# A change to a kernel

A Trainium2 kernel in raw Bass for eight cores. Each change is traced through the code before it is run; then its result is given, and at the end why.

## The inputs

From the reference program:

~~~python
kernel_name = 'mk_seq_preln_d1_jaxref_2048_a7bc33'
def setup_inputs(seed: int = 0):
    np.random.seed(seed)
    _w = jnp.asarray
    def _L0_attn_setup():
        import jax, jax.numpy as jnp
        import numpy as np
        import math
        B, T, D = (2, 2048, 2048)
        H, G, DQ, DV = (16, 4, 128, 128)
        REP = H // G
        ROPE_THETA = 10000.0
        def _rope(x):
            t = x.shape[2]
            inv_freq = 1.0 / ROPE_THETA ** (jnp.arange(0, DQ, 2, dtype=jnp.float32) / DQ)
            freqs = jnp.arange(t, dtype=jnp.float32)[:, None] * inv_freq[None, :]
            freqs = jnp.repeat(freqs, 2, axis=-1)
            cos, sin = (jnp.cos(freqs), jnp.sin(freqs))
            x2 = x.reshape(*x.shape[:-1], DQ // 2, 2)
            rot = jnp.stack([-x2[..., 1], x2[..., 0]], axis=-1).reshape(x.shape)
            return x * cos + rot * sin
        def _alibi(t):
            slopes = 2.0 ** (-jnp.arange(1, H + 1, dtype=jnp.float32) * 8.0 / H)
            pos = jnp.arange(t, dtype=jnp.float32)
            diff = jnp.abs(pos[:, None] - pos[None, :])
            return -diff[None, :, :] * slopes[:, None, None]
        key = jax.random.key(seed)
        ks = jax.random.split(key, 5)
        s = 0.02
        return {'hidden_states': jax.random.normal(ks[0], (B, T, D), jnp.float32), 'Wq': jax.random.normal(ks[1], (D, H * DQ), jnp.float32) * s, 'Wk': jax.random.normal(ks[2], (D, G * DQ), jnp.float32) * s, 'Wv': jax.random.normal(ks[3], (D, G * DV), jnp.float32) * s, 'Wo': jax.random.normal(ks[4], (H * DV, D), jnp.float32) * s, 'bo': jnp.zeros((D,), jnp.float32)}
    _L0_attn_in = _L0_attn_setup()
    def _L0_ffn_setup():
        import jax, jax.numpy as jnp
        import numpy as np
        GROUP_SIZE = 64
        def ternary_quant(w_fp32, g=GROUP_SIZE):
            w = w_fp32.astype(jnp.bfloat16)
            w_g = w.reshape(-1, g)
            scale = jnp.clip(jnp.mean(jnp.abs(w_g), axis=-1, keepdims=True), 1e-08, None)
            q = jnp.clip(jnp.round(w_g / scale), -1, 1)
            w_hat = (q * scale).reshape(w.shape)
            return w + jax.lax.stop_gradient(w_hat - w)
        def rms_norm(x):
            eps = jnp.finfo(x.dtype).eps.astype(jnp.float32)
            xf = x.astype(jnp.float32)
            inv = jax.lax.rsqrt(jnp.mean(xf * xf, axis=-1, keepdims=True) + eps)
            return (xf * inv).astype(x.dtype)
        key = jax.random.key(seed)
        k1, k2, k3 = jax.random.split(key, 3)
        B, S, D = (2, 2048, 2048)
        H = 4 * D
        x = jax.random.normal(k1, (B, S, D), dtype=jnp.float32).astype(jnp.bfloat16)
        w_gate_up = jax.random.normal(k2, (2 * H, D), dtype=jnp.float32) * 0.02
        w_proj = jax.random.normal(k3, (D, H), dtype=jnp.float32) * 0.02
        return {'x': x, 'w_gate_up': w_gate_up, 'w_proj': w_proj}
    _L0_ffn_in = _L0_ffn_setup()
    _d = {
        "L0_attn_hidden_states": _L0_attn_in["hidden_states"],
        "L0_attn_Wq": _L0_attn_in["Wq"],
        "L0_attn_Wk": _L0_attn_in["Wk"],
        "L0_attn_Wv": _L0_attn_in["Wv"],
        "L0_attn_Wo": _L0_attn_in["Wo"],
        "L0_attn_bo": _L0_attn_in["bo"],
        "L0_ffn_w_gate_up": _L0_ffn_in["w_gate_up"],
        "L0_ffn_w_proj": _L0_ffn_in["w_proj"],
    }
    _x0 = _d["L0_attn_hidden_states"]
    _d["L0_attn_hidden_states"] = jax.random.normal(jax.random.fold_in(jax.random.key(seed), 1), (2, 4096, 2048), dtype=_x0.dtype)
    del _x0
    return _d
~~~

## The kernel

This version passes the check below. Parts that the changes do not touch are left out, as marked.

~~~python
import numpy as np
import ml_dtypes
from contextlib import ExitStack
import concourse.bass as bass
import concourse.mybir as mybir
F32 = mybir.dt.float32
BF16 = mybir.dt.bfloat16
AF = mybir.ActivationFunctionType
ALU = mybir.AluOpType
AX = mybir.AxisListType
BF = ml_dtypes.bfloat16
SOFTCAP = 30.0
ROPE_THETA = 10000.0
LN_EPS = 1e-5
RMS_EPS = float(np.finfo(np.float32).eps)
SCALE_MIN = float(np.float32(BF(1e-8)))
T, D, H, G, HFF = 4096, 2048, 16, 4, 8192
DC = D // 128
NT, NCH = T // 128, T // 512
ORDER = (2, 0, 3, 4, 1, 5, 6, 7)
NSTEP = 144
NSLOT = 8
OWN = 128 * NSLOT
GW = G * 128
REP = H // G
# ... lines 26 to 28 left out
NBLK = NB1 + DC * 4
BASE = 16512
KB = 1024
CS = 1.0 / (SOFTCAP * float(np.sqrt(128.0)))
SLOPES = [float(np.float32(2.0) ** np.float32(-(h + 1) * 8.0 / H)) for h in range(H)]
def tiles_of(lane):
    return [lane + 4 * k for k in range(8)] + [t for t in range(NT) if t % 4 != lane]
def quad(b):
    return (b, 8 + 3 * b, 9 + 3 * b, 10 + 3 * b)
def wo_dc(n):
    return n if n < DC else 2 * DC - 1 - n
def wo_slot(n):
    return n % 6 if n < DC else (wo_slot(2 * DC - 1 - n) if n < DC + 6 else wo_slot(n - 6))
def wo_loaded(n):
    return n < DC or n >= DC + 6
def wo_count(n):
    return sum(1 for k in range(n + 1) if wo_loaded(k) and wo_slot(k) == wo_slot(n))
GROUPS = ([(blk, tc) for tc in range(2) for blk in range(4)]
          + [(blk, tc) for blk in range(4, NB1) for tc in range(2)])
def done(blk):
    if blk < 4:
        return 5 + blk
    return 2 * blk + 2 if blk < NB1 else 2 * NB1 + blk - NB1 + 1
def gate_count(blk, tc):
    return blk + 1 + tc if blk >= 4 else 2 * tc + blk // 2 + 1
def up_count(blk, tc):
    return blk + tc if blk >= 5 else 2 * tc + blk // 2 + 1
def chunk_items(ci, kinds):
    return [(kind, ci, i) for kind in kinds for i in range(4)]
ITEMS = (chunk_items(0, "TK") + chunk_items(1, "TK") + chunk_items(0, "V") + chunk_items(1, "V")
# ... lines 59 to 61 left out
NPRE = 28
NFRONT = 4
SHARE = [4, 4, 4, 12]
# ... lines 65 to 67 left out
STEPS = [(k, g, b) for k in range(NSLOT) for g in range(G) for b in range(k + 1)]
def place(item):
    return ITEMS.index(item)
def ended(item):
    return sum(1 for it in ITEMS[:place(item) + 1] if it[0] != "T")
def roped(item):
    return sum(1 for it in ITEMS[:place(item)] if it[0] in "KQ")
def valued(item):
    return sum(1 for it in ITEMS[:place(item)] if it[0] == "V")
def queried(item):
    return sum(1 for it in ITEMS[:place(item)] if it[0] == "Q")
def first_bank(item):
    return sum(2 if it[0] == "T" else 1 for it in ITEMS[:place(item)])
BANK_USE = [(it, j) for it in ITEMS for j in range(2 if it[0] == "T" else 1)]
def step_items(n):
    first = NPRE + sum(SHARE[:n])
    return ITEMS[first:first + SHARE[n]]
def diagonals(w):
    return sum(1 for v in range(w + 1) if STEPS[v // 2][0] == STEPS[v // 2][2])
def half_items(w):
    items = step_items(w // 2)
    cut = (len(items) + 1) // 2
    return items[cut:] if w % 2 else items[:cut]
def last_rotation(ci):
    return ("Q", ci, H - 1) if ci in (1, 4) else ("K", ci, 3)
def bf16_parts(v):
    v = np.asarray(v, dtype=np.float32)
    hi = v.astype(BF)
    r = v - hi.astype(np.float32)
    mid = r.astype(BF)
    return [hi, mid, (r - mid.astype(np.float32)).astype(BF)]
def x_slot(n):
    return n % 4 if n < 8 else n % 2
def x_count(n):
    return sum(1 for m in range(n + 1) if x_slot(m) == x_slot(n))
def x_before(n):
    return max([m for m in range(n) if x_slot(m) == x_slot(n)], default=-1)
def host_inputs(ins):
# ... lines 106 to 111 left out
    wvt = np.ascontiguousarray(wv.transpose(1, 0, 2)).reshape(128, DC * GW)
    wq = np.asarray(ins["Wq"], dtype=np.float32).reshape(DC, 128, H, 128)[:, :, :, split]
    wqt = np.ascontiguousarray(wq.transpose(2, 1, 0, 3)).reshape(H * 128, DC * 128)
    bo_fm = np.ascontiguousarray(np.asarray(ins["bo"], dtype=np.float32).reshape(128, DC))
    wo = np.asarray(ins["Wo"], dtype=np.float32).reshape(H, 128, 128, DC)
    wot = np.ascontiguousarray(wo.transpose(3, 1, 0, 2)).reshape(DC * 128, H * 128)
    w1 = np.asarray(ins["w_gate_up"], dtype=np.float32).reshape(2, 4, 128, 16, 128, 16)
    w1t = w1.transpose(1, 3, 0, 4, 5, 2).reshape(NB1 * 128, D)
    w2 = np.asarray(ins["w_proj"], dtype=np.float32).reshape(128, DC, 4, 128, 16)
    w2t = w2.transpose(1, 2, 3, 4, 0).reshape(DC * 4 * 128, 2048)
    wt = np.concatenate([w1t, w2t], axis=0)
    p = np.arange(128, dtype=np.int64)
    slope = np.array(SLOPES, dtype=np.float32)
    biasq = np.zeros((4, 32, H, 128), dtype=BF)
    for r, part in enumerate(bf16_parts(slope)):
        biasq[:, r], biasq[:, 3 + r] = part[:, None], part[:, None]
    for r, part in enumerate(bf16_parts(-slope[:, None] * p[None, :].astype(np.float32))):
        biasq[:, 6 + r] = part
    biasq = biasq.reshape(128, H * 128)
    in_maps = []
    for c in range(8):
        b, lane = c // 4, c % 4
        tiles = np.array(tiles_of(lane))
        order = (tiles[:, None] * 128 + p[None, :]).reshape(-1)
        qall = order[:OWN]
        xs = x[b][order, :]
        ang = order.astype(np.float64)[None, :] * inv[:, None]
        cos_fm = np.concatenate([np.cos(ang), np.cos(ang)]).astype(np.float32)
        sin_fm = np.concatenate([np.sin(ang), -np.sin(ang)]).astype(np.float32)
        near = np.array([tiles[t] - tiles[0] for t in quad(0)])
        dist = (128 * near[None, :, None] + p[:, None, None] - p[None, None, :]).reshape(128, 512)
        biask = np.zeros((4, 32, 8, 128), dtype=BF)
        biask[:, 0:3] = (128 * near[:, None] - 512 * np.arange(8)[None, :]).astype(BF)[:, None, :, None]
        biask[:, 3:6] = p.astype(BF)
        biask[:, 6:9] = 1.0
        biask = biask.reshape(128, 1024)
        in_maps.append(dict(
            x_all=xs, wq=wqt, wk=wkt, wv=wvt,
            wo=wot, bo_fm=bo_fm, wt=wt,
            cos_fm=cos_fm, sin_fm=sin_fm,
            ident=np.eye(128, dtype=BF), ones_sq=np.ones((128, 128), dtype=BF),
            blk4=np.kron(np.eye(32, dtype=np.float32), np.ones((4, 4), dtype=np.float32)).astype(BF),
            x_ofm=np.ascontiguousarray(
                xs[:OWN, :].T.reshape(128, DC, OWN).transpose(1, 0, 2)).reshape(D, OWN),
            biask=biask, biasq=biasq, causal=(dist <= 0).astype(BF),
        ))
    return in_maps
def assemble(results):
    out = np.empty((2, T, D), dtype=np.float32)
    for c in range(8):
        b, lane = c // 4, c % 4
        qall = (np.array(tiles_of(lane)[:NSLOT])[:, None] * 128 + np.arange(128)[None, :]).reshape(-1)
        out[b, qall, :] = results[c]["out_fm"].reshape(DC, 128, OWN).transpose(2, 1, 0).reshape(OWN, D)
    return out
SEMS = ("const wk0 wk1 wk2 wk3 wv atab tab xt0 xt1 xt2 xt3 wq0 wq1 wq2 bns bna half vareps rstd lnout ltp levac proj rope vevac "
        "qk tanh expo mask pv cevac dcopy recip ctx "
        "wo0 wo1 wo2 wo3 wo4 wo5 xin0 xin1 xin2 xin3 womm wores x1copy x1sq x1stat s2small s2rs ln2 x1store "
        "raw0 raw1 raw2 raw3 wpart wtot wsc wabs wsgn wmask wmul wq grp gate up sq sqmm "
        "r2small r2ln r2rs x1ld0 x1ld1 oscale oadd out0 out1").split()
class Prog:
    pass
def build():
    nc = bass.Bass("TRN2", target_bir_lowering=False)
    P = Prog()
    P.nc = nc
    top = ExitStack()
    EI, EO = "ExternalInput", "ExternalOutput"
    ap = {}
    for n_, sh, dt_, kd in [
        ("x_all", [T, D], F32, EI),
        ("wq", [H * 128, DC * 128], F32, EI), ("wk", [G * 128, D], F32, EI),
        ("wv", [128, DC * GW], F32, EI), ("wo", [H * 128, D], F32, EI),
        ("bo_fm", [128, DC], F32, EI),
        ("wt", [NBLK * 128, 2048], F32, EI), ("x_ofm", [D, OWN], F32, EI),
        ("cos_fm", [128, T], F32, EI), ("sin_fm", [128, T], F32, EI),
        ("ident", [128, 128], BF16, EI), ("ones_sq", [128, 128], BF16, EI), ("blk4", [128, 128], BF16, EI),
        ("biask", [128, 1024], BF16, EI), ("biasq", [128, H * 128], BF16, EI), ("causal", [128, 512], BF16, EI),
        ("out_fm", [D, OWN], F32, EO),
        ("x1s", [D, OWN], F32, "Internal"),
    ]:
        ap[n_] = nc.dram_tensor(n_, sh, dt_, kind=kd).ap()
    P.ap = ap
    P.s = {s: top.enter_context(nc.semaphore(s)) for s in SEMS}
    P.pq = top.enter_context(nc.psum_tensor("pq4", [128, 2048], F32))
    P.p4 = top.enter_context(nc.psum_tensor("pf4t", [128, 512], F32))
    P.p5 = top.enter_context(nc.psum_tensor("pf5t", [128, 512], F32))
    P.p6 = top.enter_context(nc.psum_tensor("pf6t", [128, 512], F32))
    P.p7 = top.enter_context(nc.psum_tensor("pf7t", [128, 512], F32))
    b = {}
    P.b = b
    def at(off, name, shape, dtype):
        b[name] = nc.alloc_sbuf_tensor_at(name, shape, dtype, offset=BASE + off)
        size = shape[1] * (4 if dtype == F32 else 2)
        end = off + (size + 31) // 32 * 32
        assert BASE + end <= 229344, name
        return end
# ... lines 208 to 228 left out
    o = at(o, "rt2", [128, 512], F32)
    for n_ in ("cos", "sin"):
        o = at(o, n_, [128, 512], F32)
    o = at(o, "biasq_sb", [128, H * 128], BF16)
    assert o <= 169 * KB
# ... lines 234 to 247 left out
    for i in range(6):
        o = at(o, f"wob{i}", [128, H * 128], BF16)
    for n_ in ("smm", "smv", "smr", "tmpw0"):
        o = at(o, n_, [128, 512], F32)
    o = at(o, "x1", [128, DC * OWN], F32)
    assert o <= 169 * KB
    o = 201 * KB
    for i in (0, 1):
        o = at(o, f"x1b{i}", [128, 512], BF16)
        o = at(o, f"x1q{i}", [128, 512], BF16)
    o = at(o, "tmpw1", [128, 512], F32)
    o = 2 * KB
    for i in (0, 1):
        o = at(o, f"wpart{i}", [128, 128], F32)
    for i in range(4):
        o = at(o, f"wsc{i}", [128, 128], BF16)
        o = at(o, f"wth{i}", [128, 128], BF16)
    for i in (0, 1):
        o = at(o, f"sq{i}", [128, OWN], BF16)
    o = at(o, "ln2x", [128, DC * OWN], BF16)
    for i in range(4):
        o = at(o, f"raw{i}", [128, 2048], BF16)
    for i in range(4):
        o = at(o, f"aw{i}", [128, 2048], BF16)
    o = at(o, "hn", [128, NH2 * OWN], BF16)
    o = at(9 * KB, "rbc", [128, OWN], F32)
    for i in (0, 1):
        o = at(o, f"x1l{i}", [128, OWN], F32)
        o = at(o, f"obuf{i}", [128, 512], F32)
    block = top.enter_context(nc.Block())
    block.tensor(lambda e: pe_program(e, P))
    block.scalar(lambda e: act_program(e, P))
    block.vector(lambda e: dve_program(e, P))
    block.gpsimd(lambda e: pool_program(e, P))
    block.sync(lambda e: sp_program(e, P))
    top.close()
    return nc
def pf(P, i, tw=512):
    if i < 4:
        return P.pq[:, i * 512: i * 512 + tw]
    return (P.p4, P.p5, P.p6, P.p7)[i - 4][:, 0:tw]
def own(P, name, dc, tc):
    return P.b[name][:, dc * OWN + tc * 512: dc * OWN + tc * 512 + 512]
def key_tile(P, g, st):
    o = (st // 4) * 2048 + g * 512 + (st % 4) * 128
    return P.b["kfm"][:, o:o + 128]
def value_tile(P, st):
    o = (7 - st // 4) * 2048 + (st % 4) * 512
    return P.b["vtm"][:, o:o + 512]
def q_cols(P, k, g):
    o = k * 2048 + g * 512
    return P.b["qctx"][:, o:o + 512]
def ctx_half(P, hc, tc):
    return P.b["qctx"][:, tc * 8192:(tc + 1) * 8192].rearrange("p (k f) -> p k f", f=2048)[:, :, hc * 128:hc * 128 + 128]
def lnfm(P, ci):
    return P.b["lnfm1" if ci == 0 else "lnfm0"]
def probs(P, w, i):
    return P.b[f"pr{w % 4}"][:, i * 512:(i + 1) * 512]
def chunk(P, k, c):
    return P.b[f"aw{k % 4}"][:, c * 128:(c + 1) * 128]
def sum_bank(P, k):
    return pf(P, (6 if k < 4 else 4) + k % 2)
def pe_program(e, P):
    s, b, pq = P.s, P.b, P.pq
    ident, ones = b["ident_sb"], b["ones_sq_sb"]
    e.wait_ge(s["const"], 64)
    def wait_bank(u):
        if u >= 2:
            (kind, ci, i), j = BANK_USE[u - 2]
            if kind == "T":
                e.wait_ge(s["levac"], 2 * (4 * ci + i) + j + 1)
            elif kind == "V":
                e.wait_ge(s["vevac"], valued((kind, ci, i)) + 1)
            else:
                e.wait_ge(s["rope"], 4 * roped((kind, ci, i)) + 3)
    def project(item):
# ... lines 324 to 337 left out
        bank = pf(P, 6 + u % 2)
        wait_bank(u)
        if kind == "Q":
            n = queried(item)
            e.wait_ge(s[f"wq{n % 3}"], 16 * (n // 3 + 1))
            for dc in range(DC):
                m = e.matmul(bank, b[f"wqh{n % 3}"][:, dc * 128:(dc + 1) * 128], ln[:, dc * 512:(dc + 1) * 512],
# ... lines 345 to 360 left out
    def scores(w):
# ... lines 362 to 367 left out
        for j in range(2):
            r = 32 * (2 * half + j)
            e.matmul(pf(P, 2 * half + j), b["biask_sb"][r:r + 32, (k - bq) * 128:(k - bq + 1) * 128],
                     b["biasq_sb"][r:r + 32, g * 512:(g + 1) * 512], start=True, stop=False)
        e.wait_ge(s["rope"], 4 * roped(("Q", 4 if k >= 4 else 1, 4 * g + 3)) + 4)
        last = max(ORDER.index(st // 4) for st in quad(bq))
        e.wait_ge(s["rope"], 4 * roped(("K", last, g)) + 4)
# ... lines 375 to 378 left out
    def weighted(w):
        n, half = divmod(w, 2)
        k, g, bq = STEPS[n]
        if bq == k:
            e.wait_ge(s["mask"], diagonals(w))
        else:
            e.wait_ge(s["expo"], w + 1)
        if bq == 0 and half == 0 and n:
            e.wait_ge(s["cevac"], 4 * k + g)
            e.wait_ge(s["dcopy"], 4 * k + g)
        last = max(ORDER.index(st // 4) for st in quad(bq))
        e.wait_ge(s["vevac"], valued(("V", last, 3)) + 1)
        first, end = bq == 0 and half == 0, bq == k and half == 1
        for j in range(2):
            e.matmul(P.p4[:], value_tile(P, quad(bq)[2 * half + j])[:, g * 128:(g + 1) * 128], probs(P, w, j),
                     start=first and j == 0, stop=end and j == 1)
        for j in range(2):
            m = e.matmul(P.p5[:], ones[:], probs(P, w, j), start=first and j == 0, stop=end and j == 1)
        m.then_inc(s["pv"], 1)
    for item in ITEMS[:NPRE]:
# ... lines 399 to 401 left out
    for w in range(2 * NSTEP):
        if w < 2 * NFRONT and w % 2 == 0:
            for item in step_items(w // 2):
                project(item)
        if w + 2 < 2 * NSTEP:
            scores(w + 2)
        if w >= 2 * NFRONT:
            for item in half_items(w):
                project(item)
        if w:
            weighted(w - 1)
    weighted(2 * NSTEP - 1)
    e.wait_ge(s["ctx"], 32)
    def block_sum(k):
        e.wait_ge(s["wabs"], k + 1)
        if k == 4:
            e.wait_ge(s["s2small"], 2)
        if k >= 2:
            e.wait_ge(s["wsc"], 2 * (k - 2) + 1)
        for c in range(4):
            m = e.matmul(sum_bank(P, k), b["blk4_sb"][:], b[f"aw{k % 4}"][:, c * 512:(c + 1) * 512],
                         start=(c == 0), stop=(c == 3))
        m.then_inc(s["wtot"], 1)
    def ln2_stat(n):
        tc, dc = divmod(n, DC)
        e.wait_ge(s["x1copy"], n + 1)
        if n == DC:
            e.wait_ge(s["wsc"], 8)
        e.matmul(pf(P, 4 + 2 * tc), b["ones_sq_sb"][:], b[f"x1b{n % 2}"][:], start=(dc == 0), stop=(dc == DC - 1))
        e.wait_ge(s["x1sq"], n + 1)
        e.matmul(pf(P, 5 + 2 * tc), b["ones_sq_sb"][:], b[f"x1q{n % 2}"][:], start=(dc == 0), stop=(dc == DC - 1)
                 ).then_inc(s["x1stat"], 1)
    for n in range(2 * DC):
        tc = n // DC
        wo = b[f"wob{wo_slot(n)}"]
        e.wait_ge(s[f"wo{wo_slot(n)}"], 16 * wo_count(n))
        if n >= 4:
            e.wait_ge(s["wores"], n - 3)
        for hc in range(H):
            m = e.matmul(pf(P, n % 4), wo[:, hc * 128:(hc + 1) * 128], ctx_half(P, hc, tc),
                         start=(hc == 0), stop=(hc == H - 1))
        m.then_inc(s["womm"], 1)
        if n in (5, 8, 11, 14):
            block_sum((n - 5) // 3)
        if n >= 2:
            ln2_stat(n - 2)
    def square_sum(hc):
        e.wait_ge(s["sq"], hc + 1)
        if hc == 0:
            e.wait_ge(s["s2small"], 6)
        for tc in range(2):
            m = e.matmul(pf(P, 6 + tc), b["ones_sq_sb"][:], b[f"sq{hc % 2}"][:, tc * 512: tc * 512 + 512],
                         start=(hc == 0), stop=(hc == NH2 - 1))
        m.then_inc(s["sqmm"], 1)
    for g, (blk, tc) in enumerate(GROUPS):
        if tc == 0 or blk < 4:
            e.wait_ge(s["wq"], blk + 1)
        if g < 4:
            e.wait_ge(s["wores"], 29 + g)
        else:
            pb, pt = GROUPS[g - 4]
            if pb % 2:
                e.wait_ge(s["up"], up_count(pb, pt))
            else:
                e.wait_ge(s["gate"], gate_count(pb, pt))
        for c in range(DC):
            if g == 0 or g == 4:
                e.wait_ge(s["ln2"], 32 * tc + 2 * c + 2)
            m = e.matmul(pf(P, g % 4), chunk(P, blk, c), own(P, "ln2x", c, tc), start=(c == 0), stop=(c == DC - 1))
            if c == (12 if blk < 4 else 4) and tc == 1 and blk >= 1:
                block_sum(blk + 3)
            if c == 8:
                if g == 0:
                    ln2_stat(30)
                    ln2_stat(31)
                if blk >= 4 and blk % 2 == 0 and tc == 0:
                    square_sum(blk // 2 - 2)
        m.then_inc(s["grp"], 1)
    for k in range(NB1, NBLK):
        db, sb = divmod(k - NB1, 4)
        e.wait_ge(s["wq"], k + 1)
        if sb == 0:
            if db == 0:
                e.wait_ge(s["gate"], gate_count(NB1 - 2, 1))
            elif db == 1:
                e.wait_ge(s["up"], up_count(NB1 - 1, 1))
            else:
                e.wait_ge(s["oscale"], 2 * (db - 1))
        for c in range(16):
            hc = 16 * sb + c
            for tc in range(2):
                if db == 0 and c == 15:
                    e.wait_ge(s["up"], up_count(2 * hc + 1, tc))
                m = e.matmul(pf(P, 2 * (db % 2) + tc), chunk(P, k, c), own(P, "hn", hc, tc),
                             start=(hc == 0), stop=(hc == NH2 - 1))
            if c == 7 and k in (NB1, NB1 + 2):
                square_sum(k // 2 - 2)
            if c == 10 and k + 3 < NBLK:
                block_sum(k + 3)
        m.then_inc(s["grp"], 1)
def act_program(e, P):
    s, b = P.s, P.b
    def project(item):
        kind, ci, i = item
        u = first_bank(item)
        if kind == "T":
            n = 4 * ci + i
            if i == 0 and ci >= 2:
                e.wait_ge(s["proj"], ended(item))
            for j in range(2):
                e.wait_ge(s["ltp"], 2 * n + j + 1)
                e.copy(out=lnfm(P, ci)[:].rearrange("p (dc n) -> p dc n", n=512)
                       [:, 8 * j:8 * j + 8, i * 128:(i + 1) * 128],
                       in_=pf(P, 6 + (u + j) % 2).bitcast(BF16).rearrange("p (k n) -> p k n", n=128)
                       ).then_inc(s["levac"], 1)
        elif kind == "V":
            e.wait_ge(s["proj"], ended(item))
            e.activation(out=value_tile(P, 4 * ORDER[ci] + i), in_=pf(P, 6 + u % 2), func=AF.Copy
                         ).then_inc(s["vevac"], 1)
    def leave(n):
        k, g, bq = STEPS[n]
        e.wait_ge(s["pv"], 2 * n + 2)
        e.activation(out=q_cols(P, k, g), in_=P.p4[:], func=AF.Copy).then_inc(s["cevac"], 1)
        if n >= 1:
            e.wait_ge(s["ctx"], 4 * k + g)
        e.activation(out=b["dsb"][:], in_=P.p5[:], func=AF.Copy).then_inc(s["dcopy"], 1)
    for item in ITEMS[:NPRE]:
        project(item)
    def expo(w):
        e.wait_ge(s["tanh"], w + 1)
        if w >= 4:
            e.wait_ge(s["pv"], w - 3)
        e.activation(out=b[f"pr{w % 4}"][:], in_=b[f"u{w % 2}"][:], func=AF.Exp, scale=SOFTCAP).then_inc(s["expo"], 1)
    for w in range(2 * NSTEP):
# ... lines 536 to 539 left out
        e.activation(out=b[f"u{half}"][:], in_=P.pq[:, half * 1024:(half + 1) * 1024], func=AF.Tanh, scale=CS
                     ).then_inc(s["tanh"], 1)
        if w and not (w <= 2 * NFRONT and half == 0):
            expo(w - 1)
        if w < 2 * NFRONT:
# ... lines 545 to 559 left out
    def weight_parts(k):
        e.wait_ge(s[f"raw{k % 4}"], 16 * (k // 4 + 1))
        if k >= 4:
            e.wait_ge(s["grp"], done(k - 4))
        e.activation(out=b[f"aw{k % 4}"][:], in_=b[f"raw{k % 4}"][:], func=AF.Abs).then_inc(s["wabs"], 1)
        e.wait_ge(s["wabs"], k + 1)
        e.activation(out=b[f"raw{k % 4}"][:], in_=b[f"raw{k % 4}"][:], func=AF.Sign).then_inc(s["wsgn"], 1)
    def half_rstd(tc):
        e.wait_ge(s["s2small"], 4 * tc + 4)
        e.activation(out=b["smr"][:], in_=b["smv"][:], func=AF.Ln).then_inc(s["s2rs"], 1)
        e.wait_ge(s["s2rs"], 2 * tc + 1)
        e.activation(out=b["smr"][:], in_=b["smr"][:], func=AF.Exp, scale=-0.5).then_inc(s["s2rs"], 1)
    def square(hc):
        e.wait_ge(s["up"], up_count(2 * hc + 1, 1))
        if hc >= 2:
            e.wait_ge(s["sqmm"], hc - 1)
        e.activation(out=b[f"sq{hc % 2}"][:], in_=b["hn"][:, hc * OWN:(hc + 1) * OWN], func=AF.Square
                     ).then_inc(s["sq"], 1)
    for n in range(2 * DC):
        tc = n // DC
# ... lines 580 to 589 left out
    half_rstd(1)
    for g, (blk, tc) in enumerate(GROUPS):
        if blk % 2 == 0:
            hc = blk // 2
            e.wait_ge(s["grp"], g + 1)
            if hc == 12 and tc == 0:
                e.wait_ge(s["ln2"], 4 * DC)
                e.wait_ge(s["x1store"], 32 * DC)
            e.activation(out=own(P, "hn", hc, tc), in_=pf(P, g % 4), func=AF.Silu).then_inc(s["gate"], 1)
        if tc == 1:
            weight_parts(blk + 4)
            if blk % 2 == 0 and blk >= 2:
                square(blk // 2 - 1)
    for k in range(NB1, NBLK):
        if k == NB1 + 3:
            for tc in range(2):
                rb = b["rbc"][:, tc * 512: tc * 512 + 512]
                e.wait_ge(s["r2small"], tc + 1)
                e.activation(out=rb, in_=rb, func=AF.Ln).then_inc(s["r2ln"], 1)
                e.wait_ge(s["r2ln"], tc + 1)
                e.activation(out=rb, in_=rb, func=AF.Exp, scale=-0.5).then_inc(s["r2rs"], 1)
        if k + 4 < NBLK:
            weight_parts(k + 4)
        if k == NB1:
            square(k // 2 - 1)
def dve_program(e, P):
    s, b = P.s, P.b
    def group_scales(k):
        e.wait_ge(s["wtot"], k + 1)
        e.reduce_sum(b[f"wpart{k % 2}"][:].unsqueeze(2), sum_bank(P, k).rearrange("p (c j) -> p j c", c=4), axis=AX.X
                     ).then_inc(s["wpart"], 1)
        e.wait_ge(s["wpart"], k + 1)
        e.tensor_scalar(b[f"wsc{k % 4}"][:], b[f"wpart{k % 2}"][:], 1.0 / 64, SCALE_MIN, ALU.mult, ALU.max
                        ).then_inc(s["wsc"], 1)
        e.wait_ge(s["wsc"], 2 * k + 1)
        e.tensor_scalar(b[f"wth{k % 4}"][:], b[f"wsc{k % 4}"][:], 0.5, None, ALU.mult).then_inc(s["wsc"], 1)
    def ternary(k):
        a3 = b[f"aw{k % 4}"][:].rearrange("p (c j) -> p c j", c=16)
        e.wait_ge(s["wsc"], 2 * k + 2)
        e.wait_ge(s["wabs"], k + 1)
        e.tensor_tensor(a3, a3, b[f"wth{k % 4}"][:].unsqueeze(1).broadcast_to([128, 16, 128]), ALU.is_gt
                        ).then_inc(s["wmask"], 1)
        e.wait_ge(s["wmask"], k + 1)
        e.tensor_tensor(a3, a3, b[f"wsc{k % 4}"][:].unsqueeze(1).broadcast_to([128, 16, 128]), ALU.mult
                        ).then_inc(s["wmul"], 1)
        e.wait_ge(s["wmul"], k + 1)
        e.wait_ge(s["wsgn"], k + 1)
        e.tensor_mul(b[f"aw{k % 4}"][:], b[f"aw{k % 4}"][:], b[f"raw{k % 4}"][:]).then_inc(s["wq"], 1)
    def x_stats(n):
        x, st, mv = b[f"xt{x_slot(n)}"], b[f"bst{n % 2}"], b[f"mv{n % 4}"]
        e.wait_ge(s[f"xt{x_slot(n)}"], 16 * x_count(n))
        if n >= 2:
            e.wait_ge(s["bna"], n - 1)
        if n >= 4:
            e.wait_ge(s["lnout"], n - 3)
        for c in range(4):
            e.bn_stats(st[:, 6 * c:6 * c + 6], x[:, 512 * c:512 * c + 512]).then_inc(s["bns"], 1)
        e.wait_ge(s["bns"], 4 * n + 4)
        e.bn_aggr(mv[:], st[:]).then_inc(s["bna"], 1)
    def x_normal(n):
        e.wait_ge(s["rstd"], n + 1)
        if n >= 2:
            e.wait_ge(s["ltp"], 2 * (n - 2) + 2)
        e.tensor_scalar(b[f"ln1tm{n % 2}"][:], b[f"xt{x_slot(n)}"][:], b[f"mv{n % 4}"][:, 0:1], b[f"rs{n % 4}"][:],
                        ALU.subtract, ALU.mult).then_inc(s["lnout"], 1)
    def project(item):
        kind, ci, i = item
# ... lines 657 to 672 left out
        if r:
            e.wait_ge(s["rope"], 4 * r)
        e.tensor_tensor(b["rt1"][:], ps, cos[:], ALU.mult).then_inc(s["rope"], 1)
        e.tensor_tensor(b["rt2"][0:64, :], ps[64:128, :], sin[64:128, :], ALU.mult).then_inc(s["rope"], 1)
        e.tensor_tensor(b["rt2"][64:128, :], ps[0:64, :], sin[0:64, :], ALU.mult).then_inc(s["rope"], 1)
        e.wait_ge(s["rope"], 4 * r + 3)
        if kind == "K":
# ... lines 680 to 686 left out
    def masked(w):
        pr = b[f"pr{w % 4}"][:].rearrange("p (t h q) -> p t h q", t=2, h=4)
        ca = b["causal_sb"][:, w % 2 * 256: w % 2 * 256 + 256].rearrange("p (t q) -> p t q", t=2)
        e.wait_ge(s["expo"], w + 1)
        e.tensor_tensor(pr, pr, ca.unsqueeze(2).broadcast_to([128, 2, 4, 128]), ALU.mult).then_inc(s["mask"], 1)
    def divide(n):
        k, g, bq = STEPS[n]
        e.wait_ge(s["dcopy"], 4 * k + g + 1)
        e.reciprocal(b["dsb"][:], b["dsb"][:]).then_inc(s["recip"], 1)
        e.wait_ge(s["recip"], 4 * k + g + 1)
        e.tensor_tensor(q_cols(P, k, g), q_cols(P, k, g), b["dsb"][:], ALU.mult).then_inc(s["ctx"], 1)
    x_stats(0)
    x_normal(0)
# ... lines 700 to 721 left out
    def half_moments(tc):
        k = 4 * tc
        e.wait_ge(s["x1stat"], DC * (tc + 1))
        if tc:
            e.wait_ge(s["ln2"], 2 * DC)
        e.tensor_scalar(b["smm"][:], pf(P, 4 + 2 * tc), 1.0 / D, None, ALU.mult).then_inc(s["s2small"], 1)
        e.tensor_scalar(b["smv"][:], pf(P, 5 + 2 * tc), 1.0 / D, LN_EPS, ALU.mult, ALU.add).then_inc(s["s2small"], 1)
        e.wait_ge(s["s2small"], k + 1)
        e.tensor_mul(b["smr"][:], b["smm"][:], b["smm"][:]).then_inc(s["s2small"], 1)
        e.wait_ge(s["s2small"], k + 3)
        e.tensor_sub(b["smv"][:], b["smv"][:], b["smr"][:]).then_inc(s["s2small"], 1)
    def normalize(tc, dc):
        i = DC * tc + dc
        e.wait_ge(s["s2rs"], 2 * tc + 2)
        if i >= 2:
            e.wait_ge(s["ln2"], 2 * i - 2)
        e.tensor_tensor(b[f"tmpw{i % 2}"][:], own(P, "x1", dc, tc), b["smm"][:], ALU.subtract).then_inc(s["ln2"], 1)
        e.wait_ge(s["ln2"], 2 * i + 1)
        e.tensor_tensor(own(P, "ln2x", dc, tc), b[f"tmpw{i % 2}"][:], b["smr"][:], ALU.mult).then_inc(s["ln2"], 1)
    for n in range(2 * DC):
        dc, tc = wo_dc(n), n // DC
        if n < DC and n % 4 == 0:
            e.wait_ge(s[f"xin{n // 4}"], 16)
        e.wait_ge(s["womm"], n + 1)
# ... lines 746 to 748 left out
        if n in (6, 9, 12, 15):
            group_scales(n // 3 - 2)
        if n in (7, 10, 13, 16):
            ternary(n // 3 - 2)
        if n == 18:
            half_moments(0)
        if n >= 20:
            normalize(0, n - 20)
    for dc in range(12, DC):
        normalize(0, dc)
    half_moments(1)
    for dc in range(DC):
        normalize(1, dc)
    def gated(blk, tc):
        h = own(P, "hn", blk // 2, tc)
        g = GROUPS.index((blk, tc))
        e.wait_ge(s["grp"], g + 1)
        e.wait_ge(s["gate"], gate_count(blk - 1, tc))
        e.tensor_mul(h, h, pf(P, g % 4)).then_inc(s["up"], 1)
    gated(1, 0)
    gated(3, 0)
    gated(1, 1)
    for k in range(4, NBLK + 4):
        if k < NBLK:
            group_scales(k)
            ternary(k)
        if k == 5:
            gated(3, 1)
        if 8 <= k < NB1 + 3 and k % 2 == 0:
            gated(k - 3, 0)
            gated(k - 3, 1)
        if k == NB1 + 5:
            e.wait_ge(s["sqmm"], NH2)
            e.wait_ge(s["grp"], done(NB1 - 1))
            for tc in range(2):
                e.tensor_scalar(b["rbc"][:, tc * 512: tc * 512 + 512], pf(P, 6 + tc), 1.0 / HFF, RMS_EPS,
                                ALU.mult, ALU.add).then_inc(s["r2small"], 1)
        if k >= NB1 + 6 and (k - NB1 - 6) % 4 == 0:
            db = (k - NB1 - 6) // 4
            for tc in range(2):
                n = 2 * db + tc
                ob = b[f"obuf{n % 2}"]
                e.wait_ge(s["grp"], done(NB1 + 4 * db + 3))
                e.wait_ge(s["r2rs"], tc + 1)
                if n >= 2:
                    e.wait_ge(s[f"out{n % 2}"], 16 * (n // 2))
                e.tensor_tensor(ob[:], pf(P, 2 * (db % 2) + tc), b["rbc"][:, tc * 512: tc * 512 + 512], ALU.mult
                                ).then_inc(s["oscale"], 1)
                e.wait_ge(s[f"x1ld{db % 2}"], 16 * (db // 2 + 1))
                e.wait_ge(s["oscale"], n + 1)
                e.tensor_add(ob[:], ob[:], b[f"x1l{db % 2}"][:, tc * 512: tc * 512 + 512]).then_inc(s["oadd"], 1)
def pool_program(e, P):
    s, b, ap = P.s, P.b, P.ap
    def load_wq(n):
        h = n % H
        if n >= 3:
            e.wait_ge(s["proj"], ended([it for it in ITEMS if it[0] == "Q"][n - 3]))
        e.dma_start(out=b[f"wqh{n % 3}"][:], in_=ap["wq"][h * 128:(h + 1) * 128, :]).then_inc(s[f"wq{n % 3}"], 16)
    def x_rstd(n):
        e.wait_ge(s["bna"], n + 1)
        if n >= 4:
            e.wait_ge(s["lnout"], n - 3)
        e.tensor_scalar(b[f"rs{n % 4}"][:], b[f"mv{n % 4}"][:, 1:2], LN_EPS, None, ALU.add).then_inc(s["vareps"], 1)
        e.wait_ge(s["vareps"], n + 1)
        e.tensor_tensor(b[f"rs{n % 4}"][:], b[f"rs{n % 4}"][:], b["mhalf"][:], ALU.pow).then_inc(s["rstd"], 1)
    e.memset(b["mhalf"][:], -0.5).then_inc(s["half"], 1)
    e.wait_ge(s["half"], 1)
    def load_wk(g):
        e.dma_start(out=b["wkb"][:, g * D:(g + 1) * D], in_=ap["wk"][g * 128:(g + 1) * 128, :]
                    ).then_inc(s[f"wk{g}"], 16)
    x_rstd(0)
# ... lines 820 to 825 left out
    for item in ITEMS:
        kind, ci, i = item
        if kind == "T" and 4 * ci + i + 3 < NT:
            x_rstd(4 * ci + i + 3)
            if ci == 0 and i == 1:
                e.dma_start(out=b["wvb"][:], in_=ap["wv"]).then_inc(s["wv"], 16)
            if ci == 0 and i >= 1:
                load_wq(i - 1)
        if kind == "Q" and 1 <= queried(item) < 2 * H - 2:
            load_wq(queried(item) + 2)
    def load_wo(n):
        if n >= 6:
            e.wait_ge(s["womm"], n - 5)
        dc = wo_dc(n)
        e.dma_start(out=b[f"wob{wo_slot(n)}"][:], in_=ap["wo"][dc * 128:(dc + 1) * 128, :]
                    ).then_inc(s[f"wo{wo_slot(n)}"], 16)
    def load_block(k):
        if k >= 4:
            e.wait_ge(s["wq"], k - 3)
        e.dma_start(out=b[f"raw{k % 4}"][:], in_=ap["wt"][k * 128:(k + 1) * 128, :]).then_inc(s[f"raw{k % 4}"], 16)
    e.wait_ge(s["proj"], ended(ITEMS[-1]))
    for n in range(4):
        load_wo(n)
    e.wait_ge(s["ctx"], 32)
    load_block(0)
    load_wo(4)
    load_block(1)
    load_wo(5)
    load_block(2)
    for n in range(6, 2 * DC):
        if wo_loaded(n):
            load_wo(n)
        if n == 8:
            load_block(3)
        if n in (12, 14, 17, 20):
            load_block({12: 4, 14: 5, 17: 6, 20: 7}[n])
    for k in range(8, NBLK):
        load_block(k)
def sp_program(e, P):
    s, b, ap = P.s, P.b, P.ap
    def load_x(n):
        if x_before(n) >= 0:
            e.wait_ge(s["lnout"], x_before(n) + 1)
        o = 512 * ORDER[n // 4] + 128 * (n % 4)
        e.dma_start(out=b[f"xt{x_slot(n)}"][:], in_=ap["x_all"][o:o + 128, :]).then_inc(s[f"xt{x_slot(n)}"], 16)
    def load_tables(ci):
        c = ORDER[ci]
        if ci:
            e.wait_ge(s["rope"], 4 * roped(last_rotation(ci - 1)) + 4)
        for n_ in ("cos", "sin"):
            e.dma_start(out=b[n_][:], in_=ap[n_ + "_fm"][:, c * 512:(c + 1) * 512]).then_inc(s["tab"], 16)
    for n in range(4):
        load_x(n)
    for src, dst in [("ident", "ident_sb"), ("blk4", "blk4_sb"), ("ones_sq", "ones_sq_sb"), ("bo_fm", "bo_fm_sb")]:
        e.dma_start(out=b[dst][:], in_=ap[src]).then_inc(s["const"], 16)
    load_tables(0)
    e.wait_ge(s["wk2"], 16)
    for n in range(4, 8):
        load_x(n)
    for src in ("biask", "biasq", "causal"):
        e.dma_start(out=b[src + "_sb"][:], in_=ap[src]).then_inc(s["atab"], 16)
    load_tables(1)
    for n in range(8, NT):
        load_x(n)
        if n % 4 == 3:
            load_tables(n // 4)
    def store_out(db, tc):
        n = 2 * db + tc
        e.wait_ge(s["oadd"], n + 1)
        e.dma_start(out=ap["out_fm"][db * 128:(db + 1) * 128, tc * 512: tc * 512 + 512], in_=b[f"obuf{n % 2}"][:]
                    ).then_inc(s[f"out{n % 2}"], 16)
    e.wait_ge(s["ctx"], 32)
    for i in range(4):
        e.dma_start(out=b["x1"][:].rearrange("p (dc n) -> p dc n", n=OWN)[:, 4 * i:4 * i + 4, :],
                    in_=ap["x_ofm"][512 * i:512 * i + 512, :].rearrange("(dc p) n -> p dc n", p=128)
                    ).then_inc(s[f"xin{i}"], 16)
    for n in range(2 * DC):
        dc, tc = wo_dc(n), n // DC
        e.wait_ge(s["wores"], n + 1)
        e.dma_start(out=ap["x1s"][dc * 128:(dc + 1) * 128, tc * 512: tc * 512 + 512], in_=own(P, "x1", dc, tc)
                    ).then_inc(s["x1store"], 16)
    e.wait_ge(s["x1store"], 32 * DC)
    e.wait_ge(s["grp"], done(NB1 - 1))
    for db in range(DC):
        if db >= 2:
            e.wait_ge(s["oadd"], 2 * (db - 1))
        e.dma_start(out=b[f"x1l{db % 2}"][:], in_=ap["x1s"][db * 128:(db + 1) * 128, :]
                    ).then_inc(s[f"x1ld{db % 2}"], 16)
        if db >= 1:
            for tc in range(2):
                store_out(db - 1, tc)
    for tc in range(2):
        store_out(DC - 1, tc)
    e.wait_ge(s["out0"], 256)
    e.wait_ge(s["out1"], 256)
def kernel(L0_attn_hidden_states, L0_attn_Wq, L0_attn_Wk, L0_attn_Wv,
           L0_attn_Wo, L0_attn_bo, L0_ffn_w_gate_up, L0_ffn_w_proj):
    from concourse.bass_utils import run_bass_kernel_spmd
    ins = dict(
        x=np.asarray(L0_attn_hidden_states, dtype=np.float32),
        Wq=np.asarray(L0_attn_Wq, dtype=np.float32),
        Wk=np.asarray(L0_attn_Wk, dtype=np.float32),
        Wv=np.asarray(L0_attn_Wv, dtype=np.float32),
        Wo=np.asarray(L0_attn_Wo, dtype=np.float32),
        bo=np.asarray(L0_attn_bo, dtype=np.float32),
        w_gate_up=np.asarray(L0_ffn_w_gate_up, dtype=np.float32),
        w_proj=np.asarray(L0_ffn_w_proj, dtype=np.float32),
    )
    in_maps = host_inputs(ins)
    nc = build()
    res = run_bass_kernel_spmd(nc, in_maps, core_ids=list(range(8)))
    return assemble(res.results)
~~~

## The check

Each version is built for the chip and then run in the instruction-level simulator with its race detector on. The run must end, and the outputs must be finite and agree with the reference within bounds. A version can fail by a data race, a semaphore race, a deadlock, NaN or inf, wrong values, a read of memory that it has not written, or a refusal by the build. The simulator fills memory that was never written with NaN and refuses most reads of bytes that still belong to an earlier tile. The race detector takes semaphore waits and drains, with what follows from them, as order. Queue order serves between TensorE's matmuls and transposes, except in the row-tile case below; on another engine it does not order a compute instruction's write after an earlier compute instruction's read, whatever the distance. It also counts as data races, when nothing orders them, two engines on one PSUM bank and 32-partition quadrant, reads included; two matmuls from different row tiles of one tiling mode into one bank and quadrant; and two Pool instructions in which different Q7 cores both read or both write the same 16 partitions, the cores being counted from each operand's start partition. A wait on an engine's compute instruction covers its earlier compute instructions. Most reads of SBUF or PSUM bytes last written under another tensor's name are refused, padding included.

## Change 1, to the kernel above

~~~diff
--- before.py
+++ after.py
@@ -151,6 +151,8 @@
             cos_fm=cos_fm, sin_fm=sin_fm,
             ident=np.eye(128, dtype=BF), ones_sq=np.ones((128, 128), dtype=BF),
             blk4=np.kron(np.eye(32, dtype=np.float32), np.ones((4, 4), dtype=np.float32)).astype(BF),
+            blk32=np.kron(np.eye(32, dtype=np.float32), np.ones((4, 1), dtype=np.float32)).astype(BF),
+            spread=np.tile(np.kron(np.eye(32, dtype=np.float32), np.ones((1, 4), dtype=np.float32)), (4, 1)).astype(BF),
             x_ofm=np.ascontiguousarray(
                 xs[:OWN, :].T.reshape(128, DC, OWN).transpose(1, 0, 2)).reshape(D, OWN),
             biask=biask, biasq=biasq, causal=(dist <= 0).astype(BF),
@@ -166,7 +168,7 @@
 SEMS = ("const wk0 wk1 wk2 wk3 wv atab tab xt0 xt1 xt2 xt3 wq0 wq1 wq2 bns bna half vareps rstd lnout ltp levac proj rope vevac "
         "qk tanh expo mask pv cevac dcopy recip ctx "
         "wo0 wo1 wo2 wo3 wo4 wo5 xin0 xin1 xin2 xin3 womm wores x1copy x1sq x1stat s2small s2rs ln2 x1store "
-        "raw0 raw1 raw2 raw3 wpart wtot wsc wabs wsgn wmask wmul wq grp gate up sq sqmm "
+        "raw0 raw1 raw2 raw3 sumc wsl wsplit wpart wtot wsc wabs wsgn wmask wmul wq grp gate up sq sqmm "
         "r2small r2ln r2rs x1ld0 x1ld1 oscale oadd out0 out1").split()
 class Prog:
     pass
@@ -185,6 +187,7 @@
         ("wt", [NBLK * 128, 2048], F32, EI), ("x_ofm", [D, OWN], F32, EI),
         ("cos_fm", [128, T], F32, EI), ("sin_fm", [128, T], F32, EI),
         ("ident", [128, 128], BF16, EI), ("ones_sq", [128, 128], BF16, EI), ("blk4", [128, 128], BF16, EI),
+        ("blk32", [128, 32], BF16, EI), ("spread", [128, 128], BF16, EI),
         ("biask", [128, 1024], BF16, EI), ("biasq", [128, H * 128], BF16, EI), ("causal", [128, 512], BF16, EI),
         ("out_fm", [D, OWN], F32, EO),
         ("x1s", [D, OWN], F32, "Internal"),
@@ -270,6 +273,11 @@
     for i in range(4):
         o = at(o, f"aw{i}", [128, 2048], BF16)
     o = at(o, "hn", [128, NH2 * OWN], BF16)
+    for i in (0, 1):
+        o = at(o, f"wsp{i}", [128, 384], BF16)
+    o = at(o, "wres", [128, 128], F32)
+    o = at(o, "blk32_sb", [128, 32], BF16)
+    o = at(o, "spread_sb", [128, 128], BF16)
     o = at(9 * KB, "rbc", [128, OWN], F32)
     for i in (0, 1):
         o = at(o, f"x1l{i}", [128, OWN], F32)
@@ -422,6 +430,27 @@
             m = e.matmul(sum_bank(P, k), b["blk4_sb"][:], b[f"aw{k % 4}"][:, c * 512:(c + 1) * 512],
                          start=(c == 0), stop=(c == 3))
         m.then_inc(s["wtot"], 1)
+    def slice_sum(k):
+        e.wait_ge(s["wabs"], k + 1)
+        if k == 4:
+            e.wait_ge(s["s2small"], 2)
+            e.wait_ge(s["sumc"], 32)
+        else:
+            e.wait_ge(s["wpart"], k)
+        for i in range(4):
+            m = e.matmul(P.p4[32 * i:32 * i + 32, :], b["blk32_sb"][:], b[f"aw{k % 4}"][:, i * 512:(i + 1) * 512],
+                         start=True, stop=True)
+        m.then_inc(s["wsl"], 1)
+    def spread_sum(k):
+        e.wait_ge(s["wsplit"], 4 * (k - 4) + 4)
+        if k == 4:
+            e.wait_ge(s["s2small"], 2)
+        if k >= 5:
+            e.wait_ge(s["wsc"], 2 * (k - 1) + 1)
+        for c in range(3):
+            m = e.matmul(P.p5[:, k % 2 * 128:k % 2 * 128 + 128], b["spread_sb"][:], b[f"wsp{k % 2}"][:, c * 128:(c + 1) * 128],
+                         start=(c == 0), stop=(c == 2))
+        m.then_inc(s["wtot"], 1)
     def ln2_stat(n):
         tc, dc = divmod(n, DC)
         e.wait_ge(s["x1copy"], n + 1)
@@ -468,8 +497,11 @@
             if g == 0 or g == 4:
                 e.wait_ge(s["ln2"], 32 * tc + 2 * c + 2)
             m = e.matmul(pf(P, g % 4), chunk(P, blk, c), own(P, "ln2x", c, tc), start=(c == 0), stop=(c == DC - 1))
-            if c == (12 if blk < 4 else 4) and tc == 1 and blk >= 1:
-                block_sum(blk + 3)
+            if tc == 1:
+                if c == (6 if blk >= 4 else 13) and blk >= 2:
+                    spread_sum(blk + 2)
+                if c == (1 if blk >= 4 else 11) and blk >= 1:
+                    slice_sum(blk + 3)
             if c == 8:
                 if g == 0:
                     ln2_stat(30)
@@ -496,8 +528,10 @@
                              start=(hc == 0), stop=(hc == NH2 - 1))
             if c == 7 and k in (NB1, NB1 + 2):
                 square_sum(k // 2 - 2)
-            if c == 10 and k + 3 < NBLK:
-                block_sum(k + 3)
+            if c == 8 and k + 3 < NBLK:
+                slice_sum(k + 3)
+            if c == 11 and k + 2 < NBLK:
+                spread_sum(k + 2)
         m.then_inc(s["grp"], 1)
 def act_program(e, P):
     s, b = P.s, P.b
@@ -616,13 +650,23 @@
     s, b = P.s, P.b
     def group_scales(k):
         e.wait_ge(s["wtot"], k + 1)
-        e.reduce_sum(b[f"wpart{k % 2}"][:].unsqueeze(2), sum_bank(P, k).rearrange("p (c j) -> p j c", c=4), axis=AX.X
-                     ).then_inc(s["wpart"], 1)
-        e.wait_ge(s["wpart"], k + 1)
-        e.tensor_scalar(b[f"wsc{k % 4}"][:], b[f"wpart{k % 2}"][:], 1.0 / 64, SCALE_MIN, ALU.mult, ALU.max
+        if k < 4:
+            total = b[f"wpart{k % 2}"][:]
+            e.reduce_sum(total.unsqueeze(2), sum_bank(P, k).rearrange("p (c j) -> p j c", c=4), axis=AX.X
+                         ).then_inc(s["wpart"], 1)
+            e.wait_ge(s["wpart"], k + 1)
+        else:
+            total = P.p5[:, k % 2 * 128:k % 2 * 128 + 128]
+        e.tensor_scalar(b[f"wsc{k % 4}"][:], total, 1.0 / 64, SCALE_MIN, ALU.mult, ALU.max
                         ).then_inc(s["wsc"], 1)
         e.wait_ge(s["wsc"], 2 * k + 1)
         e.tensor_scalar(b[f"wth{k % 4}"][:], b[f"wsc{k % 4}"][:], 0.5, None, ALU.mult).then_inc(s["wsc"], 1)
+    def quarter_sums(k):
+        e.wait_ge(s["wsl"], k - 3)
+        if k >= 6:
+            e.wait_ge(s["wsplit"], 4 * (k - 6) + 4)
+        e.reduce_sum(b[f"wpart{k % 2}"][:].unsqueeze(2), P.p4[:].rearrange("p (c j) -> p j c", c=4), axis=AX.X
+                     ).then_inc(s["wpart"], 1)
     def ternary(k):
         a3 = b[f"aw{k % 4}"][:].rearrange("p (c j) -> p c j", c=16)
         e.wait_ge(s["wsc"], 2 * k + 2)
@@ -768,15 +812,18 @@
     gated(1, 0)
     gated(3, 0)
     gated(1, 1)
+    quarter_sums(4)
     for k in range(4, NBLK + 4):
-        if k < NBLK:
-            group_scales(k)
-            ternary(k)
-        if k == 5:
+        if k == 6:
             gated(3, 1)
         if 8 <= k < NB1 + 3 and k % 2 == 0:
             gated(k - 3, 0)
             gated(k - 3, 1)
+        if k + 1 < NBLK:
+            quarter_sums(k + 1)
+        if k < NBLK:
+            group_scales(k)
+            ternary(k)
         if k == NB1 + 5:
             e.wait_ge(s["sqmm"], NH2)
             e.wait_ge(s["grp"], done(NB1 - 1))
@@ -859,8 +906,27 @@
             load_block(3)
         if n in (12, 14, 17, 20):
             load_block({12: 4, 14: 5, 17: 6, 20: 7}[n])
-    for k in range(8, NBLK):
-        load_block(k)
+    def split_sums(k):
+        n = 4 * (k - 4)
+        part, res, sp = b[f"wpart{k % 2}"], b["wres"], b[f"wsp{k % 2}"]
+        e.wait_ge(s["wpart"], k + 1)
+        if n:
+            e.wait_ge(s["wsplit"], n)
+        if k >= 6:
+            e.wait_ge(s["wtot"], k - 1)
+        e.tensor_scalar(sp[:, 0:128], part[:], 1.0, None, ALU.mult).then_inc(s["wsplit"], 1)
+        e.wait_ge(s["wsplit"], n + 1)
+        e.tensor_tensor(res[:], part[:], sp[:, 0:128], ALU.subtract).then_inc(s["wsplit"], 1)
+        e.wait_ge(s["wsplit"], n + 2)
+        e.tensor_scalar(sp[:, 128:256], res[:], 1.0, None, ALU.mult).then_inc(s["wsplit"], 1)
+        e.wait_ge(s["wsplit"], n + 3)
+        e.tensor_tensor(sp[:, 256:384], res[:], sp[:, 128:256], ALU.subtract).then_inc(s["wsplit"], 1)
+    split_sums(4)
+    split_sums(5)
+    for k in range(8, NBLK + 2):
+        if k < NBLK:
+            load_block(k)
+        split_sums(k - 2)
 def sp_program(e, P):
     s, b, ap = P.s, P.b, P.ap
     def load_x(n):
@@ -904,6 +970,9 @@
         e.wait_ge(s["wores"], n + 1)
         e.dma_start(out=ap["x1s"][dc * 128:(dc + 1) * 128, tc * 512: tc * 512 + 512], in_=own(P, "x1", dc, tc)
                     ).then_inc(s["x1store"], 16)
+    e.wait_ge(s["ln2"], 4 * DC)
+    for n_ in ("blk32", "spread"):
+        e.dma_start(out=b[n_ + "_sb"][:], in_=ap[n_]).then_inc(s["sumc"], 16)
     e.wait_ge(s["x1store"], 32 * DC)
     e.wait_ge(s["grp"], done(NB1 - 1))
     for db in range(DC):
~~~

### Trace

1. The diff, hunk by hunk.
   - host_inputs: adds `blk32` [128,32] and `spread` [128,128], bf16.
   - SEMS: adds `sumc`, `wsl`, `wsplit`.
   - DRAM list: adds the two inputs.
   - SBUF: adds `wsp0/1`, `wres`, `blk32_sb`, `spread_sb` after `hn`.
   - PE: `slice_sum` (p4, `wsl`) and `spread_sum` (p5, `wtot`) replace `block_sum` for k>=4, at new places in both loops.
   - DVE: `group_scales` reads p5 for k>=4; `quarter_sums` reads p4 into `wpart`; the loop is reordered and `gated(3, 1)` moves to k == 6.
   - Pool: `split_sums` is interleaved with `load_block`.
   - SP: two loads after `ln2` reaches 64.

2. Do the matrices give the same total? Each `slice_sum` matmul i writes rows 32i..32i+31. Row 32i+m holds the sum over partitions 4m..4m+3 of columns 512i..512i+511. `quarter_sums` adds the four 128-column pieces. `spread[32i+m, p]` is 1 where p//4 == m, so the output at p adds the four slices of its own group: 4 partitions times 16 chunks is 64 values, as before. The hi, mid and remainder bf16 parts add back in fp32, so precision holds. This closes.

3. Operands. lhsT [128,32] with the output at partitions 0/32/64/96 is a column tile, whose position the Trainium skill takes from the output's start partition; TensorE queue order fails only across row tiles, and these share one. Each matmul has `start=True` on its own quadrant, and `first_mm` clears per bank and quadrant, so the four do not disturb one another. Pool touches only `wpart`, `wres` and `wsp`, all SBUF. DVE's `tensor_scalar` takes one PSUM input.

4. SBUF overlay. From 2 KiB: wpart to 3, wsc/wth to 5, sq to 9, ln2x to 41, raw to 57, aw to 73, hn (64 x 2 KiB) to 201 KiB. Then wsp0 is 201–201.75, wsp1 to 202.5, wres to 203, blk32_sb to 203.0625, spread_sb to 203.3125. These lie over x1b0, x1q0 and x1b1; tmpw1 starts at 205. Can an old read still be pending? PE reads x1b/x1q in `ln2_stat`, counted by `x1stat`. `half_moments(1)` waits for 32 of them, and `ln2` = 64 follows it. SP waits `ln2` 64 before the loads. Pool's first write waits `wpart` 5, after `wsl` 1, after `sumc` 32. All ordered, and each name is written before it is read: both loads are behind `sumc` 32, and `wsp` is behind `wsplit`.

5. PSUM banks. p4: `slice_sum(4)` waits `s2small` 2, past the reads of banks 4 and 5 by `half_moments(0)`; slice k>=5 waits `wpart` k, which is `quarter_sums(k-1)` done. p5: `spread_sum(4)` has the same `s2small` wait; k>=5 waits `wsc` 2(k-1)+1, the p5 read of `group_scales(k-1)`. DVE waits `wsl` k-3 and `wtot` k+1. Banks 6 and 7 keep their users. No pair of engines meets.

6. Buffer reuse.
   - `wpart[k%2]`: for k=4 and 5 the old readers are `group_scales(2)` and `(3)`, whose `wsc` 5 and 7 DVE has waited on; from k=6 `wsplit` 4(k-6)+4 covers both Pool reads of k-2.
   - `wsp`: `wtot` k-1 at k=6 is 5, meaning `spread_sum(4)` done.
   - `wres`: `wsplit` n covers the previous block.
   - `aw`: `ternary(k)` waits `wsc` 2k+2, behind `wtot` k+1, behind `slice_sum(k)` on PE's queue.
   - `wsc`/`wth`: readers in `ternary(k-4)` are waited through `wmask` and `wmul`.
   - The removed `wpart` wait guarded an SBUF operand which k>=4 no longer reads.

7. Counts. `wpart` is 4 after k=3 and k+1 after `quarter_sums(k)`. `wtot` is 4 after the block sums and k+1 after the spread. `wsplit` gains four per block. Each has one engine as producer. `sumc` is awaited only at its full 32.

8. Can the start deadlock? GROUPS run (0..3,0), then (0..3,1). At g=5 (blk 1) slice(4) needs `wabs` 5, which ACT gives after grp 5, and `ln2` 64, already needed by g=4. DVE passes `gated(1, 1)` at grp 6, then quarter(4). At g=6, c=11, slice(5) needs wpart 5; c=13 spread(4) needs split(4). Pool reaches that after load_block(7), which needs only `wq` 4. At g=7 slice(6) needs quarter(5), and spread(5) needs split(5) and group(4): both are ahead in DVE's order, quarter(5) then group(4).
   g=8 needs wq 5 (ternary 4). g=9: slice(7) at c=1 needs quarter(6), DVE k=5; spread(6) needs split(6), Pool k=8, whose load waits wq 5. DVE k=6 does `gated(3, 1)` on grp 8, then quarter(7), group(6). g=11 needs `up` 4, which is that gated. No cycle.

9. A middle trip. DVE k=8: gated(5,0) and (5,1) need grp 11 and 12; PE ends g=11 after spread(7), which needs wsc 13 from group(6). Then quarter(9) needs slice(9) at (6,1), c=1, which needs quarter(8), done at k=7. group(8) needs spread(8) at c=6, needing split(8): Pool k=10, wq 7, ternary(6). Every need points to earlier work. `up` order is still (1,0), (3,0), (1,1), (3,1), (5,0), so the `up_count` values 1..5 fit.

10. The tail, with w1t's shape giving NB1 = 128. (127,1) does slice(130), spread(129). PE k=128 does slice(131) at c=8, needing quarter(130) from DVE k=129, and spread(130) at c=11, needing split(130): Pool k=132, wq 129. DVE k=130 does gated(127,*) first, so ACT's square(63) and PE's square_sum(63) at k=130 proceed. DVE k=133 passes group(133) once PE 131 reaches c=11; only afterwards does it give the `r2small` that ACT at 131 needs, and PE 131 needs only weight_parts(134), issued at ACT k=130. PE 136 needs `oscale` 2 from DVE k=134, whose needs are in PE 132 and grp of 131. The last slice and spread are for NBLK-1; Pool runs to split(NBLK-1). Everything ends.

11. SP: the new loads sit before the `x1store` wait, with all stores already issued; `ln2` 64 does not depend on SP's later work. Lines left out in host_inputs, build and the PE and ACT programs carry no changed line that decides this.

12. Weighing. No fault was found. The riskiest new access is the Pool-written `wsp` over the old x1b0/x1q0 bytes together with the p4/p5 handoff; `e.wait_ge(s["ln2"], 4 * DC)` with `sumc` closes the first, and `e.wait_ge(s["wpart"], k)` and the `wsc` wait close the second. The forecast is a pass, the remaining doubt being builder rules on column-tiled outputs and mixed-dtype Pool operands.

Verdict before the run: it passes the check (chance of passing: 88 in 100).

### Result

The version passed the check. It also gave the right result on a Trainium2 chip.

## Why change 1 passed

A near version failed with a data race:

~~~text
PsumBankConflict: PSUM bank conflict (core 0): PE WRITE(pf5t) and the earlier DVE READ(pf5t) both use PSUM bank 5, partitions 0-31, and nothing orders them: the earlier instruction is DVE instruction #710 and engine PE is only synchronized with DVE instructions through #709.
Prior Instruction I-20863 : DVE TensorScalarPtr out=[dt.bfloat16@wsc0_106_set:[[128, 128], [1, 128]]] in=[dt.float32@pf5t_set:[[512, 128], [1, 128]], 0.015625, 0.000000010011717677116394] op0=AluOpType.mult reverse0=False op1=AluOpType.max reverse1=False apply_transpose=False is_tensor_scalar_addr=False is_scalar_tensor_tensor=False is_tensor_tensor_scan=False negate_second_output=False  update:S[wsc]++1
[cut]
~~~

From that version to this one:

~~~diff
--- before.py
+++ after.py
@@ -446,6 +446,6 @@
         if k == 4:
             e.wait_ge(s["s2small"], 2)
-        if k >= 6:
-            e.wait_ge(s["wsc"], 2 * (k - 2) + 1)
+        if k >= 5:
+            e.wait_ge(s["wsc"], 2 * (k - 1) + 1)
         for c in range(3):
             m = e.matmul(P.p5[:, k % 2 * 128:k % 2 * 128 + 128], b["spread_sb"][:], b[f"wsp{k % 2}"][:, c * 128:(c + 1) * 128],
~~~

The place most easily broken is bank 5, where two 128-column ranges alternate. `spread_sum(k)` writes `P.p5[:, k % 2 * 128:k % 2 * 128 + 128]`, so blocks k-1 and k use disjoint columns, and a wait only for block k-2, the last user of the same columns, looks enough. The rule comes from the check, and from the Trainium skill's PSUM page too: two engines conflict by bank and 32-partition quadrant, whatever the columns.

This version waits `wsc` 2(k-1)+1 from k = 5. That is the first increment of `group_scales(k-1)`, the instruction that reads p5; for k = 5 the value is 9, since blocks 0 to 3 give 8.

The near version waited `wsc` 2(k-2)+1, and only from k = 6. Its message names a PE write of pf5t against a DVE read of pf5t columns 0 to 127 into wsc0. Likely this is `group_scales(4)` against `spread_sum(5)`: DVE runs `quarter_sums(5)` just before it, which PE reaches through `wsplit` and `wpart`, matching "only synchronized with DVE instructions through #709".

p4 has no such gap: `slice_sum(k)` waits `wpart` k, which is `quarter_sums(k-1)` complete. For k = 4, `s2small` 2 covers the earlier reads of banks 4 and 5.

The trace in hindsight. The forecast was right, and step 5 decided it: it ties `wsc` 2(k-1)+1 to the p5 read of `group_scales(k-1)`, the order whose absence the near version shows.

Step 10 is false twice as worded. "PE 131 needs only weight_parts(134)": it also waits `wq` 132, `wpart` 134, `wsplit` 520, `wsc` 265 and, at c = 15, `up` 127 and 128. "whose needs are in PE 132 and grp of 131": DVE k = 134 also waits `wsplit` 520 from Pool, `wabs` 135, `wsgn` 135 and `r2rs` 1 and 2 from ACT, and `x1ld0` 16 from SP. These waits are met, so the conclusion stands.

The result settles step 12's doubt over column-tiled outputs and mixed-dtype Pool operands. NB1 = 128 was inferred from the shape of `w1t`; NH2 = 64 in step 4 rested on a left-out line.

To carry over. When a change alternates column ranges of one PSUM bank between a TensorE writer and a VectorE reader, check that the writer waits for the reader's latest read of the bank, not for its last read of the same columns.
